# A change to a kernel

A Trainium2 kernel in Tile for eight cores. Each change is traced through the code before it is run; then its result is given, and at the end why.

## The inputs

From the reference program:

~~~python
kernel_name = 'mk_adaln_ffn_d2_seqx_r4_6b55d6'
~~~

The reference program's inputs, by name, type and shape, before any split over the cores:

~~~text
x: bfloat16 [16, 256, 512]
cond_2048: bfloat16 [16, 512]
L0_cond_rms_weight: bfloat16 [512]
L0_cond_Wk: bfloat16 [512, 512]
L0_cond_Wo: bfloat16 [512, 512]
L0_cond_ln_gamma: bfloat16 [512]
L0_cond_ln_beta: bfloat16 [512]
L0_ffn_w1: bfloat16 [2048, 512]
L0_ffn_w2: bfloat16 [2048, 512]
L0_ffn_w3: bfloat16 [512, 2048]
L1_ffn_Wr: bfloat16 [512, 8]
L1_ffn_We: bfloat16 [8, 512, 512]
L1_ffn_be: bfloat16 [8, 512]
~~~

## The kernel

This version passes the check below.

~~~python
from concourse import mybir
from concourse.masks import make_identity
F32 = mybir.dt.float32
BF16 = mybir.dt.bfloat16
F16 = mybir.dt.float16
U32 = mybir.dt.uint32
ALU = mybir.AluOpType
AF = mybir.ActivationFunctionType
AX = mybir.AxisListType
PE, DVE, ACT, POOL = mybir.EngineType.PE, mybir.EngineType.DVE, mybir.EngineType.Activation, mybir.EngineType.Pool
EIGHT = ("core_a", "core_b", "hbm")
GROUPS = [list(range(8))]
MAGIC = 1536.0
def input_shard_spec():
    return {
        "x": (EIGHT, None, None),
        "L0_ffn_w1": (EIGHT, None),
        "L0_ffn_w2": (EIGHT, None),
        "L0_ffn_w3": (None, EIGHT),
    }
def kernel(tc, ins, outs):
    nc = tc.nc
    x_d, cond_d = ins["x"], ins["cond_2048"]
    out_d = outs[0]
    V, S, G, T = nc.vector, nc.scalar, nc.gpsimd, nc.tensor
    with (
        tc.sbuf_pool(name="const", bufs=1) as cp,
        tc.sbuf_pool(name="work", bufs=2) as wp,
        tc.sbuf_pool(name="dual", bufs=2) as dp,
        tc.sbuf_pool(name="small", bufs=4) as sp,
        tc.psum_pool(name="pmm", bufs=4) as pmm,
        tc.psum_pool(name="ptr", bufs=2) as ptr,
        tc.psum_pool(name="pacc", bufs=2) as pacc,
    ):
        region = tc.manual_schedule(engines={PE, DVE, ACT, POOL})
        region.__enter__()
        st_cm = tc.sbuf_pool(name="start", bufs=1)
        stp = st_cm.__enter__()
        x_sb = cp.tile([128, 4, 512], BF16, name="x_sb")
        w12n = [stp.tile([128, 2, 512], BF16, name=f"w{k}n") for k in (1, 2)]
        w3n = stp.tile([128, 4, 256], BF16, name="w3n")
        wkn = stp.tile([128, 4, 512], BF16, name="wkn")
        won = stp.tile([128, 4, 512], BF16, name="won")
        condn = stp.tile([16, 512], BF16, name="condn")
        rmsn = stp.tile([4, 128], BF16, name="rmsn")
        gam = cp.tile([128, 512], BF16, name="gam")
        bet = cp.tile([128, 512], BF16, name="bet")
        wr = cp.tile([128, 4, 8], BF16, name="wr")
        be = cp.tile([8, 512], BF16, name="be")
        nc.sync.dma_start(out=x_sb[:], in_=x_d[:, :, :].rearrange("b (p t) c -> p b (t c)", t=2))
        nc.scalar.dma_start(out=condn[:], in_=cond_d[:, :])
        nc.scalar.dma_start(out=w12n[0][:], in_=ins["L0_ffn_w1"][:, :].rearrange("(j p) c -> p j c", p=128))
        nc.sync.dma_start(out=wkn[:], in_=ins["L0_cond_Wk"][:, :].rearrange("(a p) c -> p a c", p=128))
        nc.scalar.dma_start(out=w12n[1][:], in_=ins["L0_ffn_w2"][:, :].rearrange("(j p) c -> p j c", p=128))
        nc.sync.dma_start(out=rmsn[:], in_=ins["L0_cond_rms_weight"][:].rearrange("(a p) -> a p", p=128))
        nc.sync.dma_start(out=w3n[:], in_=ins["L0_ffn_w3"][:, :].rearrange("(a p) c -> p a c", p=128))
        nc.sync.dma_start(out=won[:], in_=ins["L0_cond_Wo"][:, :].rearrange("(a p) c -> p a c", p=128))
        nc.sync.dma_start(out=gam[:], in_=ins["L0_cond_ln_gamma"][:].partition_broadcast(128))
        nc.sync.dma_start(out=bet[:], in_=ins["L0_cond_ln_beta"][:].partition_broadcast(128))
        nc.sync.dma_start(out=wr[:], in_=ins["L1_ffn_Wr"][:, :].rearrange("(a p) e -> p a e", p=128))
        nc.sync.dma_start(out=be[:], in_=ins["L1_ffn_be"][:, :])
        sq = cp.tile([128, 512], BF16, name="sq")
        zb = stp.tile([128, 512], BF16, name="zb")
        V.memset(zb[:], 0.0)
        idb = cp.tile([128, 128], BF16, name="idb")
        make_identity(nc, idb[:])
        idh = cp.tile([128, 128], F16, name="idh")
        V.tensor_copy(idh[:], idb[:])
        id16 = cp.tile([16, 16], F32, name="id16")
        V.tensor_copy(id16[:], idb[0:16, 0:16])
        onesf = cp.tile([128, 128], F32, name="onesf")
        V.memset(onesf[:], 1.0)
        indf = cp.tile([128, 8], F32, name="indf")
        V.tensor_reduce(out=indf[:], in_=idb[:].rearrange("p (n k) -> p n k", k=16), axis=AX.X, op=ALU.add)
        ind = cp.tile([128, 8], BF16, name="ind")
        V.tensor_copy(ind[:], indf[:])
        mask2 = cp.tile([128, 64], BF16, name="mask2")
        V.tensor_tensor(out=mask2[:], in0=idb[:, 0:64], in1=idb[:, 64:128], op=ALU.add)
        iota8 = cp.tile([128, 8], F32, name="iota8")
        G.iota(iota8[:], pattern=[[1, 8]], base=0, channel_multiplier=0, allow_small_or_imprecise_dtypes=True)
        mhalf = cp.tile([128, 1], F32, name="mhalf")
        V.memset(mhalf[:], -0.5)
        coef = cp.tile([128, 8, 18], BF16, name="coef")
        V.memset(coef[:], 0.0)
        X = [cp.tile([128, 8, 136], BF16, name=f"X{b}") for b in range(2)]
        for b in range(2):
            V.memset(X[b][:, :, 0:8], 0.0)
        part = cp.tile([128, 3], F32, name="part")
        allpart = cp.tile([128, 8, 3], F32, name="allpart")
        w12 = [cp.tile([128, 8, 512], BF16, name=f"w12_{q}") for q in range(4)]
        w3 = [cp.tile([128, 8, 512], BF16, name=f"w3_{j}") for j in range(2)]
        sjs = [dp.tile([128, 2, 2, 4, 64], BF16, name="two") for j in range(2)]
        s12 = [sjs[q // 2][:, q % 2] for q in range(4)]
        s3 = [cp.tile([128, 512], BF16, name=f"s3_{j}") for j in range(2)]
        mw = cp.tile([128, 3], F32, name="mw")
        sw = cp.tile([128, 3], F32, name="sw")
        wq = [stp.tile([128, 2, 512], F16, name=f"wq{k}") for k in range(2)]
        w3q = stp.tile([128, 4, 256], F16, name="w3q")
        wkT = stp.tile([128, 4, 512], BF16, name="wkT")
        woT = stp.tile([128, 4, 512], BF16, name="woT")
        condT = cp.tile([128, 4, 16], F32, name="condT")
        qv = cp.tile([128, 4], F32, name="qv")
        W = cp.tile([128, 8, 18, 64], BF16, name="W")
        def bcast(cc, i, dst, src):
            cc.remote_dma_broadcast_einops(dst, src, remote_sem=cc.sems[i], repeat="R p c -> S p R c")
        def transpose_half(src, dst, hp, copy):
            pt = ptr.tile([128, 8, 128], BF16, name="tr")
            for h2 in range(2):
                for a in range(4):
                    T.transpose(pt[:, h2 * 4 + a], src[:, a, (2 * hp + h2) * 128:(2 * hp + h2 + 1) * 128], idb[:])
            copy(dst[:, 2 * hp:2 * hp + 2].rearrange("p a c -> p (a c)"), pt[:].rearrange("p a c -> p (a c)"))
        def rstd_pow(out, in_):
            G.tensor_tensor(out=out, in0=in_, in1=mhalf[0:out.shape[0], :], op=ALU.pow)
        def conv_weights(g, eng=G):
            eng.tensor_tensor(out=W[:, g], in0=mask2[:].unsqueeze(1).to_broadcast([128, 18, 64]),
                            in1=coef[:, g].unsqueeze(2).to_broadcast([128, 18, 64]), op=ALU.mult)
        cc_cm = tc.collective(replica_groups=GROUPS, shared_outs=[allpart[:], *[w[:] for w in w12], *[w[:] for w in w3]], sems=7)
        cc = cc_cm.__enter__()
        warm = pmm.tile([128, 512], F32, name="mm")
        def keep_warm(n):
            for _ in range(n):
                T.matmul(warm[:], lhsT=zb[:, 0:128], rhs=zb[:], start=True, stop=True)
        keep_warm(8)
        pbr = pacc.tile([128, 4, 16], F32, name="acc")
        for a in range(4):
            for b in range(2):
                for tt in range(2):
                    T.matmul(pbr[:, a, 8 * b:8 * b + 8], lhsT=x_sb[:, 2 * b + tt, a * 128:(a + 1) * 128], rhs=ind[:], start=(tt == 0), stop=(tt == 1))
        brf = stp.tile([128, 4, 16], F32, name="brf")
        V.tensor_copy(brf[:], pbr[:])
        br = stp.tile([128, 2, 4, 16], BF16, name="br")
        V.tensor_copy(br[:, 0], brf[:])
        V.tensor_tensor(out=br[:, 1], in0=brf[:], in1=br[:, 0], op=ALU.subtract)
        keep_warm(1)
        pcs = pacc.tile([128, 1024], BF16, name="acc")
        for a in range(4):
            T.transpose(pcs[:, a * 16:(a + 1) * 16], condn[:, a * 128:(a + 1) * 128], idb[0:16, 0:16])
        condn2 = woT[0:16, 2:4].rearrange("p a c -> p (a c)").rearrange("p (g s c) -> p g s c", g=8, s=2)
        for s in range(2):
            V.tensor_copy(condn2[:, :, s], condn[:].rearrange("p (g c) -> p g c", c=64))
        for g in range(8):
            T.transpose(pcs[:, 128 + 16 * g:144 + 16 * g], condn2[:, g].rearrange("p s c -> p (s c)"), idb[0:16, 0:16])
        V.tensor_copy(condT[:].rearrange("p a k -> p (a k)"), pcs[:, 0:64])
        taps = pcs[:, 128:256].rearrange("p (g k) -> p g k", k=16)
        V.tensor_copy(coef[0:64, :, 2:18], taps[0:64])
        V.tensor_copy(coef[64:128, :, 1:17], taps[64:128])
        conv_weights(0)
        conv_weights(1)
        S.activation(woT[:, 2 * 0:2 * 0 + 2], w12n[0][:], AF.Abs, accum_out=part[:, 0:1])
        transpose_half(wkn, wkT, 0, V.tensor_copy)
        transpose_half(wkn, wkT, 1, V.tensor_copy)
        S.activation(woT[:, 0:2], w12n[1][:], AF.Abs, accum_out=part[:, 1:2])
        V.tensor_reduce(out=part[:, 2:3], in_=w3n[:], axis=AX.XY, op=ALU.add, apply_absolute_value=True)
        bcast(cc, 0, allpart[:], part[:])
        pr = pacc.tile([128, 4], BF16, name="acc")
        T.transpose(pr[:], rmsn[:], idb[0:4, 0:4])
        keep_warm(3)
        V.tensor_tensor(out=qv[:], in0=pr[:], in1=condT[:, :, 1], op=ALU.mult)
        def project(wT):
            pk = pacc.tile([128, 4, 16], F32, name="acc")
            for kt in range(4):
                for i in range(2):
                    for a in range(4):
                        T.matmul(pk[:, kt], lhsT=wT[:, a, kt * 128:(kt + 1) * 128], rhs=br[:, i, a], start=(a + i == 0), stop=(a == 3 and i == 1))
            return pk
        pk = project(wkT)
        kqs = stp.tile([128, 2, 4, 16], F32, name="kqs")
        S.activation(kqs[:, 1], pk[:], AF.Square)
        V.tensor_tensor(out=kqs[:, 0], in0=pk[:], in1=qv[:].unsqueeze(2).to_broadcast([128, 4, 16]), op=ALU.mult)
        keep_warm(2)
        psc = pacc.tile([16, 2], F32, name="acc")
        for i in (1, 0):
            for kt in range(4):
                T.matmul(psc[:, i:i + 1], lhsT=kqs[:, i, kt], rhs=onesf[:, 0:1], start=(kt == 0), stop=(kt == 3))
        v16 = stp.tile([16, 3], F32, name="v16")
        V.tensor_scalar(out=v16[:, 0:1], in0=psc[:, 1:2], scalar1=1.0 / 512, scalar2=1e-6, op0=ALU.mult, op1=ALU.add)
        rstd_pow(v16[:, 1:2], v16[:, 0:1])
        V.tensor_tensor(out=v16[:, 2:3], in0=psc[:, 0:1], in1=v16[:, 1:2], op=ALU.mult)
        transpose_half(won, woT, 0, S.copy)
        transpose_half(won, woT, 1, V.tensor_copy)
        psb = pacc.tile([128, 16], F32, name="acc")
        T.matmul(psb[:], lhsT=v16[:, 2:3].to_broadcast([16, 128]), rhs=id16[:], start=True, stop=True)
        mx = stp.tile([128, 2], F32, name="mx")
        pb2 = psb[:].rearrange("p (b n) -> p b n", b=2)
        V.tensor_reduce(out=mx[:], in_=pb2, axis=AX.X, op=ALU.max)
        sc = stp.tile([128, 2, 8], F32, name="sc")
        V.tensor_tensor(out=sc[:], in0=pb2, in1=mx[:].unsqueeze(2).to_broadcast([128, 2, 8]), op=ALU.subtract)
        S.activation(sc[:], sc[:], AF.Exp)
        cc.wait_inc(cc.sems[0], 16, acquire=[allpart[:]])
        pm = pacc.tile([128, 24], F32, name="acc")
        T.matmul(pm[:], lhsT=onesf[:], rhs=allpart[:].rearrange("p r c -> p (r c)"), start=True, stop=True)
        V.tensor_reduce(out=mw[:], in_=pm[:].rearrange("p (r c) -> p c r", c=3), axis=AX.X, op=ALU.add)
        V.tensor_scalar(out=mw[:], in0=mw[:], scalar1=1.0 / (2048 * 512), scalar2=1e-5, op0=ALU.mult, op1=ALU.max)
        V.reciprocal(out=sw[:], in_=mw[:])
        def quant_w(dst, src, m):
            S.activation(dst, src, AF.Copy, scale=m, bias=MAGIC)
        def clip_w(dst):
            V.tensor_scalar(out=dst, in0=dst, scalar1=MAGIC - 1, scalar2=MAGIC + 1, op0=ALU.max, op1=ALU.min)
        for k in range(2):
            quant_w(wq[k][:, 0], w12n[k][:, 0], sw[:, k:k + 1])
        conv_weights(2)
        pP = project(woT)
        ssum = stp.tile([128, 2], F32, name="ssum")
        V.tensor_reduce(out=ssum[:], in_=sc[:], axis=AX.X, op=ALU.add)
        V.reciprocal(out=ssum[:], in_=ssum[:])
        at4 = stp.tile([128, 4, 16], F32, name="at4")
        V.tensor_tensor(out=at4[:], in0=pP[:], in1=sc[:].rearrange("p b n -> p (b n)").unsqueeze(1).to_broadcast([128, 4, 16]), op=ALU.mult)
        prf = stp.tile([128, 4, 2], F32, name="prf")
        V.tensor_reduce(out=prf[:], in_=at4[:].rearrange("p a (b n) -> p a b n", b=2), axis=AX.X, op=ALU.add)
        V.tensor_tensor(out=prf[:], in0=prf[:], in1=ssum[:].unsqueeze(1).to_broadcast([128, 4, 2]), op=ALU.mult)
        prh = stp.tile([128, 2, 4, 2], BF16, name="prh")
        V.tensor_copy(prh[:, 0], prf[:])
        V.tensor_tensor(out=prh[:, 1], in0=prf[:], in1=prh[:, 0], op=ALU.subtract)
        pproj = []
        def proj(b):
            pp = pacc.tile([128, 512], F32, name="acc")
            for a in range(4):
                for i in range(2):
                    T.matmul(pp[:, a * 128:(a + 1) * 128], lhsT=prh[:, i, a, b:b + 1].to_broadcast([128, 128]), rhs=idb[:], start=(i == 0), stop=(i == 1))
            pproj.append(pp)
        def trans12(j):
            for k in range(2):
                pt = ptr.tile([128, 8, 128], F16, name="tr")
                for it in range(4):
                    T.transpose(pt[:, it], wq[k][:, j, it * 128:(it + 1) * 128], idh[:])
                for u in range(2):
                    S.activation(s12[2 * j + u][:, k], pt[:, 0:4, u * 64:(u + 1) * 64], AF.Copy, bias=-MAGIC)
        def bcast12(j):
            for u in range(2):
                q = 2 * j + u
                bcast(cc, 1 + q, w12[q][:], s12[q].rearrange("p a b c -> p (a b c)"))
        def send3(j):
            pt = ptr.tile([128, 8, 128], F16, name="tr")
            for a in range(4):
                T.transpose(pt[:, a], w3q[:, a, j * 128:(j + 1) * 128], idh[:])
            S.activation(s3[j][:], pt[:, 0:4].rearrange("p a b -> p (a b)"), AF.Copy, bias=-MAGIC)
            bcast(cc, 5 + j, w3[j][:], s3[j][:])
        def quant_v(ss, d, name):
            v = sp.tile([128, 1], F32, name=f"{name}_v")
            V.tensor_scalar(out=v[:], in0=ss, scalar1=1.0 / d, scalar2=1e-6, op0=ALU.mult, op1=ALU.add)
            r = sp.tile([128, 1], F32, name=f"{name}_r")
            rstd_pow(r[:], v[:])
            return r
        def quant_m(r, mxv, name):
            dq = sp.tile([128, 1], F32, name=f"{name}_dq")
            V.tensor_scalar(out=dq[:], in0=mxv, scalar1=r[:], scalar2=1e-5, op0=ALU.mult, op1=ALU.max)
            V.tensor_scalar(out=dq[:], in0=dq[:], scalar1=1.0 / 127, scalar2=None, op0=ALU.mult)
            qm = sp.tile([128, 1], F32, name=f"{name}_qm")
            V.reciprocal(out=qm[:], in_=dq[:])
            V.tensor_tensor(out=qm[:], in0=qm[:], in1=r[:], op=ALU.mult)
            return qm, dq
        xqT, dq_x, qxs = {}, {}, {}
        def norm(t, late):
            z = wp.tile([128, 512], F32, name="z", bufs=4)
            (G if late else V).tensor_tensor(out=z[:], in0=x_sb[:, t], in1=pproj[t // 2][:], op=ALU.add)
            yield
            st = sp.tile([128, 6], F32, name="st")
            V.bn_stats(out=st[:], in_=z[:])
            mv = sp.tile([128, 2], F32, name="mv")
            V.bn_aggr(out=mv[:], in_=st[:])
            ve = sp.tile([128, 1], F32, name="ve")
            V.tensor_scalar(out=ve[:], in0=mv[:, 1:2], scalar1=1e-6, scalar2=None, op0=ALU.add)
            rs = sp.tile([128, 1], F32, name="rs")
            rstd_pow(rs[:], ve[:])
            yield
            if late:
                nb = sp.tile([128, 1], F32, name="nb")
                V.tensor_scalar(out=nb[:], in0=mv[:, 0:1], scalar1=rs[:], scalar2=-1.0, op0=ALU.mult, op1=ALU.mult)
                S.activation(z[:], z[:], AF.Identity, scale=rs[:], bias=nb[:])
                G.tensor_tensor(out=z[:], in0=z[:], in1=gam[:], op=ALU.mult)
                G.tensor_tensor(out=z[:], in0=z[:], in1=bet[:], op=ALU.add)
            else:
                V.scalar_tensor_tensor(out=z[:], in0=z[:], scalar=mv[:, 0:1], in1=gam[:], op0=ALU.subtract, op1=ALU.mult)
                yield
                V.scalar_tensor_tensor(out=z[:], in0=z[:], scalar=rs[:], in1=bet[:], op0=ALU.mult, op1=ALU.add)
            mz = sp.tile([128, 1], F32, name="mz")
            V.tensor_reduce(out=mz[:], in_=z[:], axis=AX.X, op=ALU.max, apply_absolute_value=True)
            ss = sp.tile([128, 1], F32, name="ssx")
            S.activation(sq[:], z[:], AF.Square, accum_out=ss[:])
            r = quant_v(ss[:], 512, "qx")
            yield
            qm, dq = quant_m(r, mz[:], "qx")
            qx = wp.tile([128, 512], F16, name="qx")
            if late:
                S.activation(qx[:], z[:], AF.Copy, scale=qm[:], bias=MAGIC)
            else:
                V.tensor_scalar(out=qx[:], in0=z[:], scalar1=qm[:], scalar2=MAGIC, op0=ALU.mult, op1=ALU.add)
            qxs[t] = qx
            dd = cp.tile([128, 2], F32, name=f"dd{t}")
            V.tensor_tensor(out=dd[:], in0=dq[:].to_broadcast([128, 2]), in1=mw[:, 0:2], op=ALU.mult)
            dq_x[t] = dd
            yield
        npt = {}
        def norm_t(t, part=None):
            if part in (None, 0):
                npt[t] = ptr.tile([128, 8, 128], F16, name="tr")
                for a in range(4):
                    T.transpose(npt[t][:, a], qxs[t][:, a * 128:(a + 1) * 128], idh[:])
            if part in (None, 1):
                xqT[t] = cp.tile([128, 4, 128], BF16, name=f"xqT{t}")
                V.tensor_scalar(out=xqT[t][:], in0=npt[t][:, 0:4], scalar1=MAGIC + 127, scalar2=-MAGIC, op0=ALU.min, op1=ALU.add)
        n0, n1, n2, n3 = (norm(t, t > 1) for t in range(4))
        clip_w(wq[0][:, 0])
        clip_w(wq[1][:, 0])
        proj(0)
        trans12(0)
        proj(1)
        bcast12(0)
        next(n0)
        pjs = cp.tile([128, 512], F32, name="pjs")
        S.copy(pjs[:], pproj[1][:])
        for k in range(2):
            quant_w(wq[k][:, 1], w12n[k][:, 1], sw[:, k:k + 1])
        next(n0)
        next(n0)
        next(n0)
        pp1, pproj[1] = pproj[1], pjs
        next(n2)
        next(n1)
        clip_w(wq[0][:, 1])
        clip_w(wq[1][:, 1])
        next(n0)
        norm_t(0, 0)
        trans12(1)
        bcast12(1)
        quant_w(w3q[:, 0:2], w3n[:, 0:2], sw[:, 2:3])
        quant_w(w3q[:, 2:4], w3n[:, 2:4], sw[:, 2:3])
        next(n3)
        next(n1)
        norm_t(0, 1)
        next(n1)
        clip_w(w3q[:])
        send3(0)
        send3(1)
        next(n1)
        next(n2)
        next(n1)
        next(n3)
        region.__exit__(None, None, None)
        region = tc.manual_schedule(engines={PE, POOL})
        region.__enter__()
        for q in range(4):
            cc.wait_inc(cc.sems[1 + q], 16, acquire=[w12[q][:]])
        for j in range(2):
            cc.wait_inc(cc.sems[5 + j], 16, acquire=[w3[j][:]])
        cc_cm.__exit__(None, None, None)
        st_cm.__exit__(None, None, None)
        we_cm = tc.sbuf_pool(name="experts", bufs=1)
        wep = we_cm.__enter__()
        we = [wep.tile([128, 4, 512], BF16, name=f"we{e}") for e in range(8)]
        for e in range(8):
            nc.sync.dma_start(out=we[e][:], in_=ins["L1_ffn_We"][e].rearrange("(a p) f -> p a f", p=128))
        x1 = cp.tile([128, 4, 512], BF16, name="x1")
        og = [cp.tile([128, 8, 512], BF16, name=f"og{t}") for t in range(4)]
        hs, mxs, sss, hT = {}, {}, {}, {}
        def up_init(t):
            hs[t] = wp.tile([128, 2, 2, 512], BF16, name="h")
            mxs[t] = sp.tile([128, 4], F32, name="mxc")
            sss[t] = sp.tile([128, 4], F32, name="ssc")
        def up(t, q):
            j, u = q // 2, q % 2
            h = hs[t]
            wv = w12[q][:].rearrange("p r (w i v) -> p r w i v", w=2, i=4)
            pa = pmm.tile([128, 512], F32, name="mm")
            for a in range(4):
                T.matmul(pa[:], lhsT=xqT[t][:, a], rhs=wv[:, :, 0, a], start=(a == 0), stop=(a == 3))
            pb = pmm.tile([128, 512], F32, name="mm")
            for a in range(4):
                T.matmul(pb[:], lhsT=xqT[t][:, a], rhs=wv[:, :, 1, a], start=(a == 0), stop=(a == 3))
            sl = wp.tile([128, 512], F32, name="z", bufs=4)
            S.activation(sl[:], pa[:], AF.Silu, scale=dq_x[t][:, 0:1])
            V.scalar_tensor_tensor(out=h[:, j, u], in0=pb[:], scalar=dq_x[t][:, 1:2], in1=sl[:], op0=ALU.mult, op1=ALU.mult)
            V.tensor_reduce(out=mxs[t][:, q:q + 1], in_=h[:, j, u], axis=AX.X, op=ALU.max, apply_absolute_value=True)
            S.activation(sq[:, 0:512], h[:, j, u], AF.Square, accum_out=sss[t][:, q:q + 1])
        dys = {}
        def quant_h(t):
            ss = sp.tile([128, 1], F32, name="ssh")
            V.tensor_reduce(out=ss[:], in_=sss[t][:], axis=AX.X, op=ALU.add)
            mh = sp.tile([128, 1], F32, name="mh")
            V.tensor_reduce(out=mh[:], in_=mxs[t][:], axis=AX.X, op=ALU.max)
            qm, dq = quant_m(quant_v(ss[:], 2048, "qh"), mh[:], "qh")
            dys[t] = sp.tile([128, 1], F32, name="dy")
            V.tensor_tensor(out=dys[t][:], in0=dq[:], in1=mw[:, 2:3], op=ALU.mult)
            qh = wp.tile([128, 2, 8, 2, 64], F16, name="qh")
            for j in range(2):
                V.tensor_scalar(out=qh[:, j].rearrange("p r u v -> p u r v"), in0=hs[t][:, j].rearrange("p u (r v) -> p u r v", r=8),
                                scalar1=qm[:], scalar2=MAGIC, op0=ALU.mult, op1=ALU.add)
            return qh
        hTs = {}
        def down_t(t, qh):
            hT = hTs[t] = wp.tile([128, 2, 8, 128], BF16, name="hT")
            for j in range(2):
                pt = ptr.tile([128, 8, 128], F16, name="tr")
                for r in range(8):
                    T.transpose(pt[:, r], qh[:, j, r].rearrange("p u v -> p (u v)"), idh[:])
                V.tensor_scalar(out=hT[:, j], in0=pt[:], scalar1=MAGIC + 127, scalar2=-MAGIC, op0=ALU.min, op1=ALU.add)
        def down_m(t):
            hT = hTs[t]
            py = pacc.tile([128, 512], F32, name="acc")
            for j in range(2):
                for r in range(8):
                    T.matmul(py[:], lhsT=hT[:, j, r], rhs=w3[j][:, r], start=(j + r == 0), stop=(j == 1 and r == 7))
            V.scalar_tensor_tensor(out=x1[:, t], in0=py[:], scalar=dys[t][:], in1=x_sb[:, t], op0=ALU.mult, op1=ALU.add)
        pX = {}
        def to_phase(t):
            b, tt = t // 2, t % 2
            if tt == 0:
                pX[b] = ptr.tile([128, 8, 128], BF16, name="tr")
            for g in range(8):
                T.transpose(pX[b][64 * tt:64 * tt + 64, g], x1[:, t, g * 64:(g + 1) * 64], idb[:])
            S.copy(X[b][64 * tt:64 * tt + 64, :, 8:136], pX[b][64 * tt:64 * tt + 64])
        def conv(b):
            xc = dp.tile([128, 4, 2, 128], BF16, name="two")
            for half in range(2):
                pc = pmm.tile([128, 4, 128], F32, name="mm")
                for gg in range(4):
                    g = 4 * half + gg
                    for d in range(9):
                        T.matmul(pc[:, gg], lhsT=W[:, g, 16 - 2 * d:18 - 2 * d].rearrange("p s c -> p (s c)"),
                                 rhs=X[b][:, g, 8 - d:136 - d], start=(d == 0), stop=(d == 8))
                pv = pc[:].rearrange("p (a g) c -> p a g c", g=2)
                for s in range(2):
                    for g2 in range(2):
                        o = xc[64 * g2:64 * g2 + 64, 2 * half:2 * half + 2, s]
                        i = pv[64 * (1 - s):64 * (1 - s) + 64, :, g2]
                        if (g2 + s) % 2 == 0:
                            S.copy(o, i)
                        else:
                            V.tensor_copy(o, i)
            return xc
        def router(t, xc):
            pl = pacc.tile([128, 8], F32, name="acc")
            for a in range(4):
                T.matmul(pl[:], lhsT=xc[:, a, t % 2], rhs=wr[:, a], start=(a == 0), stop=(a == 3))
            lg = sp.tile([128, 8], F32, name="lg")
            V.tensor_copy(lg[:], pl[:])
            v8 = sp.tile([128, 8], F32, name="v8")
            V.max(out=v8[:], in_=lg[:])
            i8 = sp.tile([128, 8], U32, name="i8")
            V.max_index(out=i8[:], in_max=v8[:], in_values=lg[:])
            gi = sp.tile([128, 4], F32, name="gi")
            V.tensor_copy(gi[:, 0:2], i8[:, 0:2])
            dl = sp.tile([128, 1], F32, name="dl")
            V.tensor_tensor(out=dl[:], in0=v8[:, 0:1], in1=v8[:, 1:2], op=ALU.subtract)
            th = sp.tile([128, 1], F32, name="th")
            S.activation(th[:], dl[:], AF.Tanh, scale=0.5)
            V.tensor_scalar(out=gi[:, 2:3], in0=th[:], scalar1=0.5, scalar2=0.5, op0=ALU.mult, op1=ALU.add)
            V.tensor_scalar(out=gi[:, 3:4], in0=th[:], scalar1=-0.5, scalar2=0.5, op0=ALU.mult, op1=ALU.add)
            g1 = sp.tile([128, 8], F32, name="g1")
            V.tensor_scalar(out=g1[:], in0=iota8[:], scalar1=gi[:, 0:1], scalar2=gi[:, 2:3], op0=ALU.is_equal, op1=ALU.mult)
            gt = cp.tile([128, 8], F32, name=f"gt{t}")
            V.tensor_scalar(out=gt[:], in0=iota8[:], scalar1=gi[:, 1:2], scalar2=gi[:, 3:4], op0=ALU.is_equal, op1=ALU.mult)
            V.tensor_tensor(out=gt[:], in0=gt[:], in1=g1[:], op=ALU.add)
            gb = sp.tile([128, 8], BF16, name="gb")
            V.tensor_copy(gb[:], gt[:])
            return gt, gb
        def gate_t(t, gb):
            pg = ptr.tile([8, 128], BF16, name="tr")
            T.transpose(pg[:], gb[:], idb[:])
            gT = cp.tile([8, 128], BF16, name=f"gT{t}")
            V.tensor_copy(gT[:], pg[:])
            return gT
        accs, outs_t = {}, {}
        def moe(t, xc, gt, experts, gb=None, c=slice(0, 512)):
            n = c.stop - c.start
            if t not in accs:
                accs[t] = wp.tile([128, 512], F32, name="macc")
                outs_t[t] = wp.tile([128, 512], BF16, name="o")
            acc, o = accs[t], outs_t[t]
            for e in experts:
                pe = pmm.tile([128, n], F32, name="mm")
                for a in range(4):
                    T.matmul(pe[:], lhsT=xc[:, a, t % 2], rhs=we[e][:, a, c], start=(a == 0), stop=(a == 3))
                V.scalar_tensor_tensor(out=(o[:, c] if e == 7 else acc[:, c]), in0=pe[:], scalar=gt[:, e:e + 1],
                                       in1=(x1[:, t, c] if e == 0 else acc[:, c]), op0=ALU.mult, op1=ALU.add)
                if e == 3:
                    if gb is not None:
                        gTs[t] = gate_t(t, gb)
                    pbe = pacc.tile([128, n], F32, name="acc")
                    T.matmul(pbe[:], lhsT=gTs[t][:], rhs=be[:, c], start=True, stop=True)
                    V.tensor_tensor(out=acc[:, c], in0=pbe[:], in1=acc[:, c], op=ALU.add)
        gTs = {}
        def store(co, i, t, c=slice(0, 512)):
            b, tt = t // 2, t % 2
            co.wait_inc(co.sems[i], 16, acquire=[og[t][:, :, c]])
            nc.sync.dma_start(out=out_d[:, :, c].rearrange("(r b) (p q) c -> b q p r c", b=2, q=2)[b, tt], in_=og[t][:, :, c])
        with tc.collective(replica_groups=GROUPS, shared_outs=[g[:] for g in og], sems=5, stream="out") as co:
            up_init(0)
            up_init(1)
            up(0, 0)
            next(n2)
            next(n3)
            up(0, 1)
            norm_t(1)
            up(1, 0)
            next(n2)
            next(n3)
            up(1, 1)
            up(0, 2)
            up(1, 2)
            norm_t(2)
            up(0, 3)
            q0 = quant_h(0)
            up(1, 3)
            q1 = quant_h(1)
            for g in range(3, 8):
                conv_weights(g)
            up_init(2)
            up(2, 0)
            norm_t(3)
            up(2, 1)
            down_t(0, q0)
            up(2, 2)
            down_m(0)
            down_t(1, q1)
            up(2, 3)
            q2 = quant_h(2)
            down_m(1)
            up_init(3)
            up(3, 0)
            to_phase(0)
            to_phase(1)
            up(3, 1)
            down_t(2, q2)
            xc0 = conv(0)
            down_m(2)
            gt0, gb0 = router(0, xc0)
            gt1, gb1 = router(1, xc0)
            up(3, 2)
            to_phase(2)
            up(3, 3)
            q3 = quant_h(3)
            moe(0, xc0, gt0, range(0, 5), gb0)
            down_t(3, q3)
            moe(0, xc0, gt0, range(5, 7))
            down_m(3)
            moe(0, xc0, gt0, range(7, 8))
            bcast(co, 0, og[0][:], outs_t[0][:])
            to_phase(3)
            moe(1, xc0, gt1, range(0, 2))
            xc1 = conv(1)
            moe(1, xc0, gt1, range(2, 4), gb1)
            gt2, gb2 = router(2, xc1)
            gt3, gb3 = router(3, xc1)
            moe(1, xc0, gt1, range(4, 8))
            bcast(co, 1, og[1][:], outs_t[1][:])
            moe(2, xc1, gt2, range(8), gb2)
            bcast(co, 2, og[2][:], outs_t[2][:])
            lo, hi = slice(0, 256), slice(256, 512)
            moe(3, xc1, gt3, range(8), gb3, lo)
            bcast(co, 3, og[3][:, :, lo], outs_t[3][:, lo])
            moe(3, xc1, gt3, range(8), None, hi)
            bcast(co, 4, og[3][:, :, hi], outs_t[3][:, hi])
            for t in range(3):
                store(co, t, t)
            store(co, 3, 3, lo)
            store(co, 4, 3, hi)
        we_cm.__exit__(None, None, None)
        region.__exit__(None, None, None)
~~~

## The check

Each version is built for the chip and then run in the instruction-level simulator with its race detector on. The run must end, and the outputs must be finite and agree with the reference within bounds. A version can fail by a data race, a semaphore race, a deadlock, NaN or inf, wrong values, a read of memory that it has not written, or a refusal by the build. The simulator fills memory that was never written with NaN and refuses most reads of bytes that still belong to an earlier tile. Tile gives a tile its slot at its first write; tiles of one tag take their slots in the order in which the code first writes them, while other ready work may be reordered; a deadlock over slots is found when the kernel is built. The race detector takes semaphore waits and drains, with what follows from them, as order. Queue order serves between TensorE's matmuls and transposes, except in the row-tile case below; on another engine it does not order a compute instruction's write after an earlier compute instruction's read, whatever the distance. It also counts as data races, when nothing orders them, two engines on one PSUM bank and 32-partition quadrant, reads included; two matmuls from different row tiles of one tiling mode into one bank and quadrant; and two Pool instructions in which different Q7 cores both read or both write the same 16 partitions, the cores being counted from each operand's start partition. A wait on an engine's compute instruction covers its earlier compute instructions. Most reads of SBUF or PSUM bytes last written under another tensor's name are refused, padding included.

## Change 1, to the kernel above

~~~diff
--- before.py
+++ after.py
@@ -229,12 +229,15 @@
             for u in range(2):
                 q = 2 * j + u
                 bcast(cc, 1 + q, w12[q][:], s12[q].rearrange("p a b c -> p (a b c)"))
+                cc.wait_inc(cc.sems[1 + q], 16, acquire=[w12[q][:]])
+        w3_ready = {}
         def send3(j):
             pt = ptr.tile([128, 8, 128], F16, name="tr")
             for a in range(4):
                 T.transpose(pt[:, a], w3q[:, a, j * 128:(j + 1) * 128], idh[:])
-            S.activation(s3[j][:], pt[:, 0:4].rearrange("p a b -> p (a b)"), AF.Copy, bias=-MAGIC)
+            w3_ready[j] = S.activation(s3[j][:], pt[:, 0:4].rearrange("p a b -> p (a b)"), AF.Copy, bias=-MAGIC)
             bcast(cc, 5 + j, w3[j][:], s3[j][:])
+            cc.wait_inc(cc.sems[5 + j], 16, acquire=[w3[j][:]])
         def quant_v(ss, d, name):
             v = sp.tile([128, 1], F32, name=f"{name}_v")
             V.tensor_scalar(out=v[:], in0=ss, scalar1=1.0 / d, scalar2=1e-6, op0=ALU.mult, op1=ALU.add)
@@ -299,12 +302,41 @@
             if part in (None, 1):
                 xqT[t] = cp.tile([128, 4, 128], BF16, name=f"xqT{t}")
                 V.tensor_scalar(out=xqT[t][:], in0=npt[t][:, 0:4], scalar1=MAGIC + 127, scalar2=-MAGIC, op0=ALU.min, op1=ALU.add)
+        hs, mxs, sss, hT = {}, {}, {}, {}
+        def up_init(t):
+            hs[t] = wp.tile([128, 2, 2, 512], BF16, name="h")
+            mxs[t] = sp.tile([128, 4], F32, name="mxc")
+            sss[t] = sp.tile([128, 4], F32, name="ssc")
+        ups = {}
+        def up(t, q, post=True):
+            j, u = q // 2, q % 2
+            h = hs[t]
+            wv = w12[q][:].rearrange("p r (w i v) -> p r w i v", w=2, i=4)
+            pa = pmm.tile([128, 512], F32, name="mm")
+            for a in range(4):
+                T.matmul(pa[:], lhsT=xqT[t][:, a], rhs=wv[:, :, 0, a], start=(a == 0), stop=(a == 3))
+            pb = pmm.tile([128, 512], F32, name="mm")
+            for a in range(4):
+                T.matmul(pb[:], lhsT=xqT[t][:, a], rhs=wv[:, :, 1, a], start=(a == 0), stop=(a == 3))
+            ups[t, q] = pa, pb
+            if post:
+                up_post(t, q)
+        def up_post(t, q):
+            j, u = q // 2, q % 2
+            h = hs[t]
+            pa, pb = ups.pop((t, q))
+            sl = wp.tile([128, 512], F32, name="z", bufs=4)
+            S.activation(sl[:], pa[:], AF.Silu, scale=dq_x[t][:, 0:1])
+            V.scalar_tensor_tensor(out=h[:, j, u], in0=pb[:], scalar=dq_x[t][:, 1:2], in1=sl[:], op0=ALU.mult, op1=ALU.mult)
+            V.tensor_reduce(out=mxs[t][:, q:q + 1], in_=h[:, j, u], axis=AX.X, op=ALU.max, apply_absolute_value=True)
+            S.activation(sq[:, 0:512], h[:, j, u], AF.Square, accum_out=sss[t][:, q:q + 1])
         n0, n1, n2, n3 = (norm(t, t > 1) for t in range(4))
         clip_w(wq[0][:, 0])
         clip_w(wq[1][:, 0])
         proj(0)
         trans12(0)
         proj(1)
+        keep_warm(6)
         bcast12(0)
         next(n0)
         pjs = cp.tile([128, 512], F32, name="pjs")
@@ -314,64 +346,45 @@
         next(n0)
         next(n0)
         next(n0)
+        clip_w(wq[0][:, 1])
+        clip_w(wq[1][:, 1])
+        trans12(1)
+        keep_warm(3)
         pp1, pproj[1] = pproj[1], pjs
         next(n2)
-        next(n1)
-        clip_w(wq[0][:, 1])
-        clip_w(wq[1][:, 1])
         next(n0)
         norm_t(0, 0)
-        trans12(1)
+        keep_warm(2)
+        next(n1)
+        norm_t(0, 1)
         bcast12(1)
         quant_w(w3q[:, 0:2], w3n[:, 0:2], sw[:, 2:3])
         quant_w(w3q[:, 2:4], w3n[:, 2:4], sw[:, 2:3])
+        next(n1)
         next(n3)
         next(n1)
-        norm_t(0, 1)
+        clip_w(w3q[:])
         next(n1)
-        clip_w(w3q[:])
+        up_init(0)
+        up(0, 0, False)
         send3(0)
         send3(1)
-        next(n1)
         next(n2)
         next(n1)
-        next(n3)
         region.__exit__(None, None, None)
         region = tc.manual_schedule(engines={PE, POOL})
         region.__enter__()
-        for q in range(4):
-            cc.wait_inc(cc.sems[1 + q], 16, acquire=[w12[q][:]])
-        for j in range(2):
-            cc.wait_inc(cc.sems[5 + j], 16, acquire=[w3[j][:]])
+        up_post(0, 0)
         cc_cm.__exit__(None, None, None)
         st_cm.__exit__(None, None, None)
         we_cm = tc.sbuf_pool(name="experts", bufs=1)
         wep = we_cm.__enter__()
         we = [wep.tile([128, 4, 512], BF16, name=f"we{e}") for e in range(8)]
         for e in range(8):
-            nc.sync.dma_start(out=we[e][:], in_=ins["L1_ffn_We"][e].rearrange("(a p) f -> p a f", p=128))
+            ld = nc.sync.dma_start(out=we[e][:], in_=ins["L1_ffn_We"][e].rearrange("(a p) f -> p a f", p=128))
+            tc.add_manual_dep(ld.ins, w3_ready[1].ins.name, mybir.DependencyInfo(mybir.DependencyClass.Sync, mybir.DependencyReason.DATA), reason="expert loads follow the weight exchange")
         x1 = cp.tile([128, 4, 512], BF16, name="x1")
         og = [cp.tile([128, 8, 512], BF16, name=f"og{t}") for t in range(4)]
-        hs, mxs, sss, hT = {}, {}, {}, {}
-        def up_init(t):
-            hs[t] = wp.tile([128, 2, 2, 512], BF16, name="h")
-            mxs[t] = sp.tile([128, 4], F32, name="mxc")
-            sss[t] = sp.tile([128, 4], F32, name="ssc")
-        def up(t, q):
-            j, u = q // 2, q % 2
-            h = hs[t]
-            wv = w12[q][:].rearrange("p r (w i v) -> p r w i v", w=2, i=4)
-            pa = pmm.tile([128, 512], F32, name="mm")
-            for a in range(4):
-                T.matmul(pa[:], lhsT=xqT[t][:, a], rhs=wv[:, :, 0, a], start=(a == 0), stop=(a == 3))
-            pb = pmm.tile([128, 512], F32, name="mm")
-            for a in range(4):
-                T.matmul(pb[:], lhsT=xqT[t][:, a], rhs=wv[:, :, 1, a], start=(a == 0), stop=(a == 3))
-            sl = wp.tile([128, 512], F32, name="z", bufs=4)
-            S.activation(sl[:], pa[:], AF.Silu, scale=dq_x[t][:, 0:1])
-            V.scalar_tensor_tensor(out=h[:, j, u], in0=pb[:], scalar=dq_x[t][:, 1:2], in1=sl[:], op0=ALU.mult, op1=ALU.mult)
-            V.tensor_reduce(out=mxs[t][:, q:q + 1], in_=h[:, j, u], axis=AX.X, op=ALU.max, apply_absolute_value=True)
-            S.activation(sq[:, 0:512], h[:, j, u], AF.Square, accum_out=sss[t][:, q:q + 1])
         dys = {}
         def quant_h(t):
             ss = sp.tile([128, 1], F32, name="ssh")
@@ -428,12 +441,16 @@
                         else:
                             V.tensor_copy(o, i)
             return xc
+        pls = {}
         def router(t, xc):
-            pl = pacc.tile([128, 8], F32, name="acc")
+            b = t // 2
+            if t % 2 == 0:
+                pls[b] = pacc.tile([128, 2, 8], F32, name="acc")
+            pl = pls[b][:, t % 2]
             for a in range(4):
-                T.matmul(pl[:], lhsT=xc[:, a, t % 2], rhs=wr[:, a], start=(a == 0), stop=(a == 3))
+                T.matmul(pl, lhsT=xc[:, a, t % 2], rhs=wr[:, a], start=(a == 0), stop=(a == 3))
             lg = sp.tile([128, 8], F32, name="lg")
-            V.tensor_copy(lg[:], pl[:])
+            V.tensor_copy(lg[:], pl)
             v8 = sp.tile([128, 8], F32, name="v8")
             V.max(out=v8[:], in_=lg[:])
             i8 = sp.tile([128, 8], U32, name="i8")
@@ -473,9 +490,9 @@
                     T.matmul(pe[:], lhsT=xc[:, a, t % 2], rhs=we[e][:, a, c], start=(a == 0), stop=(a == 3))
                 V.scalar_tensor_tensor(out=(o[:, c] if e == 7 else acc[:, c]), in0=pe[:], scalar=gt[:, e:e + 1],
                                        in1=(x1[:, t, c] if e == 0 else acc[:, c]), op0=ALU.mult, op1=ALU.add)
-                if e == 3:
-                    if gb is not None:
-                        gTs[t] = gate_t(t, gb)
+                if e == 2 and gb is not None:
+                    gTs[t] = gate_t(t, gb)
+                if e == 6:
                     pbe = pacc.tile([128, n], F32, name="acc")
                     T.matmul(pbe[:], lhsT=gTs[t][:], rhs=be[:, c], start=True, stop=True)
                     V.tensor_tensor(out=acc[:, c], in0=pbe[:], in1=acc[:, c], op=ALU.add)
@@ -485,15 +502,14 @@
             co.wait_inc(co.sems[i], 16, acquire=[og[t][:, :, c]])
             nc.sync.dma_start(out=out_d[:, :, c].rearrange("(r b) (p q) c -> b q p r c", b=2, q=2)[b, tt], in_=og[t][:, :, c])
         with tc.collective(replica_groups=GROUPS, shared_outs=[g[:] for g in og], sems=5, stream="out") as co:
-            up_init(0)
             up_init(1)
-            up(0, 0)
+            up(0, 1)
+            norm_t(1)
+            next(n2)
+            up(1, 0)
+            next(n3)
             next(n2)
             next(n3)
-            up(0, 1)
-            norm_t(1)
-            up(1, 0)
-            next(n2)
             next(n3)
             up(1, 1)
             up(0, 2)
~~~

### Trace

1. The hunks in order.
   - `bcast12`: a `wait_inc` on `sems[1 + q]` follows each broadcast.
   - `send3`: a `wait_inc` on `sems[5 + j]` follows, and the ACT write of `s3[j]` is kept in `w3_ready[j]`.
   - `up_init` and `up` move earlier; `up` is split into matmuls (tag "mm") and `up_post` (tag "z", `h`, `mxs`, `sss`, `sq`).
   - The first region is reordered: `keep_warm(6)`, `(3)`, `(2)`, an earlier `trans12(1)`, moved `n1` steps, and `up(0, 0, False)` before `send3`.
   - Six later waits go; `up_post(0, 0)` opens the second region.
   - The `we` loads gain a manual dependency.
   - `router` puts the logits of two values of `t` in one "acc" tile [128, 2, 8].
   - `moe` moves the gate transpose to e == 2 and the bias to e == 6.
   - The steps of n2 and n3 and the first `up` calls are reordered.

2. Can the early waits hang the eight cores? For j=0 the order is broadcast on sem 1, wait for 16, broadcast on sem 2, wait for 16; for j=1 it is sems 3 and 4, then 5 and 6 in `send3`. Every core sends on sem k before it waits on sem k. The data sent on sem 1 is `s12[0]`, from `trans12(0)`, which depends on `sems[0]` and local work only. By induction each wait is met by sends that need only earlier waits. Pool operations behind a wait, such as `rstd_pow` in n0's second step, are delayed, not blocked. No cycle.

3. Are all six removed waits replaced? j=0,1 and u=0,1 give q=0..3, hence sems 1 to 4 with `acquire=[w12[q][:]]`. `send3(0)` and `send3(1)` give sems 5 and 6 with `w3[j]`. Within `cc`, each of these semaphores has one broadcast and one wait with the same threshold. All six waits precede `cc_cm.__exit__`.

4. Does `up(0, 0, False)` read settled bytes? It reads `w12[0]`, acquired in `bcast12(0)`, and `xqT[0]`, written by `norm_t(0, 1)`, which now precedes `bcast12(1)`. `norm_t(0, 0)` follows the fifth `next(n0)`, which sets `qxs[0]`. `dq_x[0]` is set in the same step. Every producer stands before its reader.

5. Counting generator steps. n0: 1, then 3, then 1, giving 5. n1: after `keep_warm(2)`, after `quant_w`, after `next(n3)`, after `clip_w(w3q[:])`, and last in the region, giving 5. n2: one before `send3`, one after, two in the collective, giving 4. n3: one, then three in the collective, giving 4. `norm_t(1)` follows n1's fifth step; `norm_t(2)` and `norm_t(3)` follow the complete n2 and n3. The swap to `pjs` precedes the first `next(n2)`, so Pool never takes a PSUM operand. Counts agree.

6. Does the moved `trans12(1)` read clipped weights? `quant_w(wq[k][:, 1])` comes first, both `clip_w` calls next, then `trans12(1)`. It writes `s12[2]` and `s12[3]`, and `bcast12(1)` sends them later. Tag "tr" has 2 slots: two tiles here, one for `npt[0]`, two in `send3`, each evacuated by ACT or DVE without later PE work. `npt[0]` is drained by `norm_t(0, 1)` before `send3`. No slot is stranded.

7. "mm" slots (4): `warm`, then pa and pb of (0,0), then pa of (0,1); the fifth, pb of (0,1), takes `warm`'s slot, whose last use is `keep_warm(2)` in the first region. (1,0) needs the slots of (0,0), freed by `up_post(0, 0)`. `zb` is zeroed at the start and its last read precedes `st_cm.__exit__`. This closes.

8. "z" slots (4): n0, n2, n1, n3, then sl(0,0) on n0's slot, n0 being finished. Could sl(0,1) wait for ever? If it takes n1's slot or sl(0,0)'s, both are free by then. If it had to take n2's, n2's remaining steps need ACT, DVE, Pool and the "qx" slot of n0, already transposed; none of them needs up(0,1)'s result. n3's `qx` needs n1's slot, freed by `norm_t(1)`, which on PE follows only the matmuls of up(0,1); step 7 gives those their banks. No cycle under either reading.

9. Early `h`, `mxc`, `ssc`: the pools are already open and the tag sizes do not change. `up_post(0, 0)` writes `h`, `mxs` and `sss` column 0; the later `up(0, q)` calls write the other columns before `quant_h(0)`, so 4 of 4 are filled. It touches nothing of the start pool. SBUF does not grow, so no sum is needed.

10. The manual dependency: `ld.ins` to the name of the ACT copy in `send3(1)`. Read as its reason states, each load waits for an ACT instruction of the earlier region, and that instruction needs only `w3q` transposes and no `we` tile. Eight edges onto an earlier instruction make no cycle. The reason string and the argument order speak for this direction.

11. Shared logits tile: does `router(1)` collide with the DVE copy of `router(0)`? The Trainium skill page on PSUM says two engines on one bank and quadrant at once is an error, and that `first_mm` clears the whole bank's bits but not its data. Both uses belong to one tile, so Tile orders `V.tensor_copy(lg[:], pl)` of slice 0 against the matmuls into slice 1. Group 0 is complete before group 1's start, so cleared bits harm nothing. The calls are adjacent (0,1 and 2,3), so a tile is never held across other "acc" work.

12. `moe`: t=0 runs 0..4 with `gb0` (gate at e=2), then 5,6 (bias at 6), then 7. t=1 runs 0,1; 2,3 with `gb1`; 4..7. t=2 runs all eight. t=3 lo sets `gTs[3]`, and hi reuses it with gb `None`. The bias enters `acc` before e=7 writes `o`, so it is counted once. `gate_t` needs one "tr" slot while `pX[1]` holds the other; it drains by DVE. Sound.

13. Weighing: no certain fault appears. The riskiest new access is the early PE read of `w12[0]` inside the first region, closed by `cc.wait_inc(cc.sems[1 + q], 16, acquire=[w12[q][:]])`. What remains is the direction of the manual edge. The forecast is a pass.

Verdict before the run: it passes the check (chance of passing: 82 in 100).

### Result

The version passed the check.

## Why change 1 passed

A near version failed with a data race:

~~~text
concourse.bass_interp.WorkerRaceCondition: Worker process crashed during simulation: 1 (exit code 1), 2 (exit code 1), 3 (exit code 1), 4 (exit code 1), 5 (exit code 1), 6 (exit code 1), 7 (exit code 1), 8 (exit code 1)
Worker 1 raised bass_rust.RaceCondition: Multi-core race on w12_0_176: prior op issued by core 0, current op issued by core 0 (detected on core 0)
READ(w12_0_176) without proper synchronization with prior op WRITE(w12_0_176) that updates collective_1_88 to 2, but this READ only waited on collective_1_88 >= 0.
[cut]
~~~

From that version to this one:

~~~diff
--- before.py
+++ after.py
@@ -230,4 +230,5 @@
                 q = 2 * j + u
                 bcast(cc, 1 + q, w12[q][:], s12[q].rearrange("p a b c -> p (a b c)"))
+                cc.wait_inc(cc.sems[1 + q], 16, acquire=[w12[q][:]])
         w3_ready = {}
         def send3(j):
@@ -237,4 +238,5 @@
             w3_ready[j] = S.activation(s3[j][:], pt[:, 0:4].rearrange("p a b -> p (a b)"), AF.Copy, bias=-MAGIC)
             bcast(cc, 5 + j, w3[j][:], s3[j][:])
+            cc.wait_inc(cc.sems[5 + j], 16, acquire=[w3[j][:]])
         def quant_v(ss, d, name):
             v = sp.tile([128, 1], F32, name=f"{name}_v")
@@ -374,8 +376,4 @@
         region.__enter__()
         up_post(0, 0)
-        for q in range(4):
-            cc.wait_inc(cc.sems[1 + q], 16, acquire=[w12[q][:]])
-        for j in range(2):
-            cc.wait_inc(cc.sems[5 + j], 16, acquire=[w3[j][:]])
         cc_cm.__exit__(None, None, None)
         st_cm.__exit__(None, None, None)
~~~

The change moves `up(0, 0, False)` ahead of `send3(0)`, into the first region. Its matmuls read `w12[0]`, which all eight cores fill by push broadcast on `cc.sems[1]`. This is where it could most easily have broken.

The line that keeps it right is `cc.wait_inc(cc.sems[1 + q], 16, acquire=[w12[q][:]])`, now directly after each broadcast in `bcast12`. Called as it is here, `wait_inc` runs nothing by itself: it declares that the semaphore will gain 16 (2 from each of eight senders), and reads and writes of the acquired buffer that come later in the code wait for that count, while those that come earlier do not. `bcast12(0)` stands before `up(0, 0, False)`, so the read of `w12[0]` waits.

The near version declared the same waits only after `up_post(0, 0)`, in the second region. The early matmuls then stood before the declaration and did not wait for the broadcast. The message says so: a READ of `w12_0_176` against a WRITE that updates `collective_1_88` to 2, where the READ "only waited on collective_1_88 >= 0". The message names no instruction, but in the code only the matmuls of `up(0, 0, False)` read `w12[0]` before that declaration, so the READ is one of them. The rule comes from the tools' settled facts and agrees with the message.

On a chip. No chip run of this version is shown, and a pass in the simulator leaves that open.

The trace in hindsight. The forecast was right. Step 4 decided it, with step 3's count of six replaced waits: `w12[0]` is "acquired in `bcast12(0)`" before the read.

Step 2 is false in its model: "Pool operations behind a wait, such as `rstd_pow` in n0's second step, are delayed, not blocked", and each wait is met by "sends that need only earlier waits". These `wait_inc` calls hold no engine, so they delay neither n0's `rstd_pow` nor the later sends of `cc`; later users of the acquired buffer wait. That each broadcast stands before its wait in the code is true. Its finding of no cycle stands.

Step 10 rests on a guess: the direction of the manual edge is taken from "the reason string and the argument order". The pass settles that this edge causes no deadlock in the build or simulator. Steps 7 and 8 argued that no slot cycle arises, step 8 without knowing which slot sl(0,1) takes; the pass agrees with both.

To carry over. When a reader of a broadcast destination is moved earlier, check that the `wait_inc` acquiring that buffer stands before it in the code, since accesses of the buffer that stand before the `wait_inc` do not wait for the count.
